# A change to a kernel

A Trainium2 kernel in raw Bass. Each change is traced through the code before it is run; then its result is given, and at the end why.

## The inputs

From the reference program:

~~~python
kernel_name = 'mk_xattn_ffn_d4_seqx_r8_2a48ef'
~~~

The reference program's inputs, by name, type and shape:

~~~text
x: float32 [4, 512, 128]
ctx_1024: float32 [4, 77, 128]
mask_Bx1xSxS2_bk1: bool [4, 1, 512, 77]
mask_BxS2_ik0: int32 [4, 77]
mask_1x1xSxS2_bk0: bool [1, 1, 512, 77]
L0_xattn_Wq: float32 [128, 128]
L0_xattn_bq: float32 [128]
L0_xattn_Wk: float32 [128, 128]
L0_xattn_bk: float32 [128]
L0_xattn_Wv: float32 [128, 128]
L0_xattn_bv: float32 [128]
L0_xattn_Wo: float32 [128, 128]
L0_xattn_bo: float32 [128]
L0_ffn_ln_gamma: float32 [128]
L0_ffn_ln_beta: float32 [128]
L0_ffn_gate_w: float32 [8, 128]
L0_ffn_w1: float32 [8, 256, 128]
L0_ffn_w2: float32 [8, 128, 256]
L1_xattn_q_w: float32 [128, 128]
L1_xattn_q_b: float32 [128]
L1_xattn_k_w: float32 [128, 128]
L1_xattn_k_b: float32 [128]
L1_xattn_v_w: float32 [128, 128]
L1_xattn_v_b: float32 [128]
L1_ffn_Wg: float32 [8, 128, 512]
L1_ffn_Wu: float32 [8, 128, 512]
L1_ffn_Wd: float32 [8, 512, 128]
L2_xattn_Wq: float32 [128, 128]
L2_xattn_Wk: float32 [128, 128]
L2_xattn_Wv: float32 [128, 128]
L2_xattn_Wo: float32 [128, 128]
L2_ffn_w1_shared: float32 [128, 512]
L2_ffn_w2_shared: float32 [512, 128]
L2_ffn_w1_routed: float32 [8, 128, 512]
L2_ffn_w2_routed: float32 [8, 512, 128]
L2_ffn_w_router: float32 [128, 8]
L3_xattn_gamma_media: float32 [128]
L3_xattn_beta_media: float32 [128]
L3_xattn_gamma_lat: float32 [128]
L3_xattn_beta_lat: float32 [128]
L3_xattn_Wq: float32 [128, 1024]
L3_xattn_bq: float32 [1024]
L3_xattn_Wkv: float32 [128, 2048]
L3_xattn_bkv: float32 [2048]
L3_xattn_Wo: float32 [1024, 128]
L3_xattn_bo: float32 [128]
L3_ffn_gate_w: float32 [128, 8]
L3_ffn_w1: float32 [8, 128, 512]
L3_ffn_w3: float32 [8, 128, 512]
L3_ffn_w2: float32 [8, 512, 128]
~~~

## The kernel

This version passes the check below. Parts that the changes do not touch are left out, as marked.

~~~python
import concourse.bass as bass
from concourse import mybir
from contextlib import ExitStack
B, S, D = 4, 512, 128
KC = 77
P = 128
NT = B * S // P
TB = 4
NB = NT // TB
EPS = 1e-5
NE = 8
H, HD = 16, 8
# ... lines 13 to 21 left out
LH, LD = 8, 128
KEYS = S + KC
KP = KC + 1
KW = S + KP
K0 = 296
NU = LH * NB
XS = 8
# ... lines 29 to 32 left out
BK = 256
NSTAT = NE
NDYN = 2 * B * S // BK - 1
NBLK = NSTAT + NDYN
CAP = B * S
RW = D + 2 * NE
SLOT_ROWS = 17 * 1024
FAR = 8192.0
RIN = 8
# ... lines 42 to 45 left out
def build(nc, x_in, ctx_t, ctx_rows, mask0, mask1, mask2, attn_w, cols, rows, gates,
# ... lines 47 to 53 left out
    with stack:
# ... lines 55 to 61 left out
        def bank(n, width=512):
            return psum[:, n * 512:n * 512 + width]
        def bcast(ap, n, at):
            ap = ap.unsqueeze(at)
            return ap.broadcast_to([n if d == at else size for d, size in enumerate(ap.shape)])
        x = sb("x", [P, NT, D])
        xn = sb("xn", [P, NT, D])
# ... lines 69 to 72 left out
        xh = sb("xh", [P, NB * KW], f32r)
# ... lines 74 to 76 left out
        def tiles(b):
            return slice(b * TB, (b + 1) * TB)
        def ycols(b):
            return slice(b * S, (b + 1) * S)
# ... lines 81 to 127 left out
        with ExitStack() as lives:
            shared = lives.enter_context(nc.sbuf_tensor("shared", [P, 3 * NT * P], f32))
        blocks_r = sb("blocks_r", [P, 2 * 3 * BK], f32r)
        blocks_f = sb("blocks_f", [P, 3 * NT * P - 2 * 3 * BK])
# ... lines 132 to 175 left out
        comb_dram = [nc.dram_tensor(f"comb_dram{n}", [NE, NT * P], f32, kind="Internal").ap() for n in range(3)]
# ... lines 177 to 184 left out
        crow = wraw[0:KC, 2048:2048 + B * D].rearrange("k (b d) -> k b d", b=B)
# ... lines 186 to 188 left out
        wqx = [qh[:, :], k3[:, 0:S], k3[:, S:2 * S]]
        wqxl = [ql[:, :], k3[:, 2 * S:3 * S], k3[:, 3 * S:4 * S]]
# ... lines 191 to 194 left out
        lessmean = [act_out[(b + 1) % 2][:].rearrange("p (t d) -> p t d", d=D) for b in range(NB)]
# ... lines 196 to 199 left out
        tok = sb("tok", [P, NT])
# ... lines 201 to 205 left out
        def parts_of(tensor, at):
            def part(width):
                ap = tensor[:, at[0]:at[0] + width]
                at[0] += width
                return ap
            return part
        part = parts_of(shared, [XS * KW + 2 * 512])
        sel = part(TB * 2 * NE).rearrange("p (t k e) -> p t k e", t=TB, k=2)
        spread_pos = part(TB * 2 * NE).rearrange("p (t k e) -> p t k e", t=TB, k=2)
        based = part(TB * NE).rearrange("p (t e) -> p t e", t=TB)
        pos = [part(TB * 2).bitcast(i32).rearrange("p (t k) -> p t k", t=TB) for s in range(2)]
        posf = part(TB * 2).rearrange("p (t k) -> p t k", t=TB)
        cnt = part(NE)
        nd = part(NE)
        cum = part(NE)
        part = parts_of(blocks_f, [0])
        rowin = [part(2 * RW).rearrange("p (c n) -> p c n", c=2) for s in range(RIN)]
        bxh = [blocks_r[:, s * BK:(s + 1) * BK] for s in range(3)]
        bxl = [blocks_r[:, (3 + s) * BK:(4 + s) * BK] for s in range(3)]
        yT = [part(BK) for s in range(2)]
        yrow = [part(BK) for s in range(3)]
        cmp7 = part(NE * 7).rearrange("p (e i) -> p e i", e=NE)
        cume = part(NE * NE).rearrange("p (e f) -> p e f", e=NE)
        full = part(NDYN * NE).rearrange("p (j e) -> p j e", e=NE)
        pick = part(NDYN * NE).rearrange("p (j e) -> p j e", e=NE)
        dyn = part(NDYN * NE).rearrange("p (j e) -> p j e", e=NE)
        blk_e, blk_i, blk_n, blk_r = [part(NDYN) for s in range(4)]
        rem = part(NBLK)
# ... lines 234 to 252 stand in the diff
        dve_step, pool_step = sem("dve_step"), sem("pool_step")
        mv_ready, xn_ready, r2_ready = sem("mv_ready"), sem("xn_ready"), sem("r2_ready")
        xT_ps, xh_done, xl_done = sem("xT_ps"), sem("xh_done"), sem("xl_done")
        yT_ps, x_added = sem("yT_ps"), sem("x_added")
        k_ps, k_free, kh_done, kl_done = sem("k_ps"), sem("k_free"), sem("kh_done"), sem("kl_done")
# ... lines 258 to 272 left out
        comb_stored = sems("comb_stored", NB)
# ... lines 274 to 286 left out
        rows_sent, y_sent = sems("rows_sent", 2), sems("y_sent", 3)
        bt_ps, bx_high, bx_ready, meta_ready = sem("bt_ps"), sem("bx_high"), sem("bx_ready"), sem("meta_ready")
        yt_done, yz_ps, yrow_done = sem("yt_done"), sem("yz_ps"), sem("yrow_done")
# ... lines 290 to 295 left out
        class Steps:
            def __init__(self, eng, s):
                self.eng, self.sem, self.n = eng, s, 0
            def link(self, ins):
                self.n += 1
                ins.then_inc(self.sem, 1)
                self.eng.wait_ge(self.sem, self.n)
# ... lines 303 to 307 left out
        def experts(name, index, route, w_dram, count, U, nf, gated, func, nth):
            f = Experts()
            f.name, f.index, f.route, f.w, f.E, f.U, f.nf, f.gated, f.func, f.nth = (
                name, index, route, w_dram, count, U, nf, gated, func, nth)
# ... lines 312 to 322 left out
            for s in range(U):
                f.w_before[s], f.cb_before[s] = weight_loads[s], route_loads[s]
                weight_loads[s] += len([e for e in range(count) if e % U == s])
                route_loads[s] += len([e for e in range(U, NE) if e % U == s]) if route is not None else 0
# ... lines 327 to 332 left out
            for s in range(f.NS):
                late = nf if route == 0 and s < U * NB else 0
# ... lines 335 to 338 left out
        F2 = experts("f2", 5, 1, f2, NE + 1, 3, 4, False, ACT.Silu, 2)
        FFNS = [F0, F1, F2]
        F3 = Experts()
        F3.index, F3.route, F3.nth, F3.NK, F3.end = 7, 2, 4, 2 * NBLK, 2 * NBLK + LAG
        F3.g_ready, F3.g_used, F3.u_ready, F3.hf_done = F1.g_ready, F1.g_used, F1.u_ready, F1.hf_done
# ... lines 344 to 350 stand in the diff
            return 16 * 2 * TB * n
        def results_sent(n):
            return 32 * n
        WIDE_NTH = 3
        def weights(f, e):
# ... lines 356 to 362 left out
        def turn_plan(f):
            plan = {}
            for b in range(NB):
# ... lines 366 to 369 left out
                if b == 0 and f is not F2:
                    place(plan, k + (2 if f.gated else 3), ("q", 0))
            return plan
        for f in FFNS:
# ... lines 374 to 376 left out
        def attention_plan(l):
            f = FFNS[l]
            plan = {}
            for b in range(B):
# ... lines 381 to 383 left out
                if f.route is not None and b < 2:
# ... lines 385 to 428 left out
        for f in FFNS:
# ... lines 430 to 458 left out
        def key_cols(b, t):
            return slice(b * KW + t * P, b * KW + (t + 1) * P) if t < 4 else slice(b * KW + S, b * KW + S + KC)
        def key_rows(t):
            return slice(0, P if t < 4 else KC)
        def queries_stacked(eng, nth, j):
            eng.wait_ge(qst_in[nth % 2][j], 16 * 6 * (nth // 2 + 1))
        def mask_of(l, t):
            return t if l == 0 else NT + t // TB if l == 1 else NT + TB + t % TB
        def weights_in(eng, f, e):
            eng.wait_ge(w_in[e % f.U], 16 * (f.w_before[e % f.U] + e // f.U + 1))
        def routes_in(eng, f, e, b):
            if e < f.U:
                eng.wait_ge(cb_first[b], 16 * sum(g.U for g in FFNS if g.route is not None and g.route <= f.route))
            else:
                eng.wait_ge(cb_in[e % f.U], 16 * (f.cb_before[e % f.U] + e // f.U))
# ... lines 474 to 483 stand in the diff
            sp.dma_start(ctxT[:], ctx_t).then_inc(ctx_loaded, 16)
            sp.dma_start(aw[:], attn_w).then_inc(ctx_loaded, 16)
            sp.dma_start(pcols[:], cols).then_inc(small_loaded, 16)
            sp.dma_start(prows[:, 0:2, :], bcast(rows[0:2, :], P, 0)).then_inc(small_loaded, 16)
            sp.dma_start(bo[:], rows[2:3, :].broadcast_to([P, D])).then_inc(small_loaded, 16)
            sp.dma_start(x[:], x_in.rearrange("b (t p) d -> p (b t) d", p=P)).then_inc(x_loaded, 16)
            sp.dma_start(m0u, mask0.rearrange("b o (t p) k -> p (b o t) k", p=P)).then_inc(mask_loaded, 16)
            sp.dma_start(m1i, bcast(mask1, P, 0)).then_inc(mask_loaded, 16)
# ... lines 492 to 505 left out
            def stack_queries(l, b):
# ... lines 507 to 510 left out
                elif l and b == 1:
                    sp.wait_ge(FFNS[l - 1].h_used, FFNS[l - 1].NK)
# ... lines 513 to 519 left out
            def load_weights(f, e):
                if e >= f.U:
                    sp.wait_ge(f.split, e - f.U + 1)
                elif f is F0:
# ... lines 524 to 526 left out
                else:
                    before = FFNS[FFNS.index(f) - 1]
                    sp.wait_ge(before.split, before.E)
                    if f is F1:
# ... lines 531 to 533 left out
            def store_routes(f, b):
                sp.wait_ge(combT_done, NB * f.route + b + 1)
                sp.dma_start(comb_dram[f.route][:, ycols(b)], combT(b)).then_inc(comb_stored[b], 16)
            def spread_routes(f, b):
                sp.wait_ge(comb_stored[b], 16 * (f.route + 1))
# ... lines 539 to 541 left out
            def feed(f):
# ... lines 543 to 545 left out
                if f.route is not None:
                    for b in range(early):
                        store_routes(f, b)
                    sp.wait_ge(pt_ready, 2 * NSTEP * (f.nth + 1))
# ... lines 550 to 553 left out
                for e in range(f.U, f.E):
                    if f.route is not None and e < NE:
                        sp.wait_ge(f.y_used, f.last_of[e - f.U] + 1)
                        sp.dma_start(combs[e % f.U], comb_dram[f.route][e:e + 1, :].broadcast_to([P, NT * P])
# ... lines 558 to 560 left out
                    if f is F1:
                        if e == f.U:
                            sp.wait_ge(pt_ready, 2 * NSTEP * (f.nth + 1))
# ... lines 564 to 566 left out
                if f is F1:
# ... lines 568 to 579 left out
            def load_block_weights(j, which):
                if j >= WS:
                    sp.wait_ge(F3.h_used, F3.before + 2 * (j - WS) + 2)
# ... lines 583 to 590 left out
            def load_block_rows(j, at):
                if j >= RIN:
                    sp.wait_ge(bt_ps, j - RIN + 1)
                    sp.wait_ge(meta_ready, j - RIN + 1)
                if j >= len(row_in):
                    sp.wait_ge(row_in[j % len(row_in)], row_landed(j - len(row_in)))
                sp.dma_start(rowin[j % RIN], slots_dram[at, :].rearrange("(c p) n -> p c n", c=2)
                             ).then_inc(row_in[j % len(row_in)], 16)
            def dynamic_rows(j):
                if j == NSTAT:
                    sp.wait_ge(tables, 2)
                at = sp.value_load(tab[0:1, 1, j - NSTAT:j - NSTAT + 1], min_val=0, max_val=NE * CAP - BK)
                load_block_rows(j, bass.ds(at, BK))
# ... lines 604 to 615 stand in the diff
                sp.wait_ge(xo_ready, 5 * (NU - 4))
                load_block_weights(5, 5)
# ... lines 618 to 623 stand in the diff
                for j in range(RIN):
                    load_block_rows(j, slice(j * CAP, j * CAP + BK))
                for j in range(NBLK):
                    if RIN <= j + RIN < NSTAT:
                        load_block_rows(j + RIN, slice((j + RIN) * CAP, (j + RIN) * CAP + BK))
                    elif j + RIN < NBLK:
                        dynamic_rows(j + RIN)
# ... lines 631 to 638 left out
            for l in range(3):
                for b in range(1, B):
                    stack_queries(l, b)
                feed(FFNS[l])
                if l < 2:
                    for e in range(FFNS[l + 1].U):
                        load_weights(FFNS[l + 1], e)
# ... lines 646 to 658 stand in the diff
            g = nc.gpsimd
            g.memset(nhalf[:], -0.5)
            g.memset(ident[:], 0.0)
            g.memset(identb[:], 0.0)
            g.iota(tok[:], [[P, NT]], base=0, channel_multiplier=1, allow_small_or_imprecise_dtypes=True)
            g.iota(bases[:], [[CAP, NE]], base=0, channel_multiplier=0, allow_small_or_imprecise_dtypes=True)
# ... lines 665 to 670 left out
            for w in (xh, xl):
# ... lines 672 to 713 left out
            def enter(n, b):
# ... lines 715 to 727 left out
                if n == 7:
# ... lines 729 to 731 left out
                    g.tensor_tensor(out=rowbuf[b % 2][:, :, 0:D], in0=lessmean[b], in1=bcast(rstd[:, c], D, 2),
                                    op=ALU.mult).then_inc(xn_ready, 1)
                    return
                st.link(g.tensor_tensor(out=dst, in0=x[:, c, :], in1=bcast(mv[:, c, 0], D, 2), op=ALU.subtract))
                g.tensor_tensor(out=dst, in0=dst, in1=bcast(rstd[:, c], D, 2), op=ALU.mult
# ... lines 737 to 740 left out
            def mask_keys(l, b):
                k = k3[0:KS, l * NG * B * KC:(l + 1) * NG * B * KC].bitcast(f32).rearrange(
                    "r (g b k) -> r g b k", g=NG, b=B)[:, :, b, :]
                g.tensor_tensor(out=kst[:, b], in0=bcast(k, HG, 2), in1=bcast(bcast(hm32[:], NG, 1), KC, 3),
                                op=ALU.mult).then_inc(kst_ready, 1)
            def split(f, e, parts=1):
# ... lines 747 to 751 left out
                elif f is F0:
# ... lines 753 to 755 left out
                else:
                    before = FFNS[FFNS.index(f) - 1]
# ... lines 758 to 769 left out
            def send_rows(b, t):
                if t == 0:
                    pool.wait_ge(row_ready, b + 1)
                    pool.wait_ge(pos_ready, b + 1)
                    pool.wait_ge(xn_ready, NB * F3.index + b + 1)
                    if b == 0:
                        pool.wait_ge(slots_zero, 16)
                for k in range(2):
                    g.indirect_dma_start(
                        out=slots_dram, out_offset=bass.IndirectOffsetOnAxis(ap=pos[b % 2][:, t, k:k + 1], axis=0),
# ... lines 780 to 813 stand in the diff
                rsqrt(rstd2[KB, 0:B], cmv[:, :, 1], vpe[KB, 0:B], nhv[KB, 0:B], rtmp[KB, 0:B], nhalf[KB, 0:B])
                for b in range(B):
                    ins = g.tensor_scalar(crow[:, b, :], crow[:, b, :], cmv[:, b, 0:1], rstd2[KB, b:b + 1],
                                          ALU.subtract, ALU.mult)
                ins.then_inc(med_ready, 1)
# ... lines 819 to 825 left out
            for b in range(NB):
                pool.wait_ge(xn_ready, b + 1)
                xb = x[:, tiles(b), :]
                g.tensor_tensor(out=xb, in0=xb, in1=bcast(bo[:], TB, 1), op=ALU.add).then_inc(bo_added, 1)
# ... lines 830 to 832 left out
            for l in range(3):
                f = FFNS[l]
# ... lines 835 to 843 left out
                for e in range(f.U, f.E):
                    split(f, e)
                    if f is F1:
                        split_ahead(e - f.U)
                if f is F1:
# ... lines 849 to 860 left out
            enter(7, 3)
            for t in range(TB):
                send_rows(3, t)
            block_meta(0)
            block_meta(1)
# ... lines 866 to 872 stand in the diff
            def x_high(n, b, src):
                act.wait_ge(xT_ps, NB * n + b + 1)
                a.activation(xh[:, xcol(b)], src, ACT.Copy).then_inc(xh_done, 1)
            def x_turned(b):
                act.wait_ge(xT_ps, NB * F3.index + b + 1)
                if b:
                    act.wait_ge(lg_ps, NB * F3.route + b)
                a.activation(xcT, bank(7), ACT.Copy).then_inc(xh_done, 1)
            def x_high_wide(b):
                act.wait_ge(xg_ready, b + 1)
                a.activation(xh[:, xcol(b)], xg[b % 2], ACT.Copy).then_inc(xh_done, 1)
            def q_high(l, b, src):
# ... lines 885 to 890 left out
                else:
                    ins = a.activation(qh[:], src, ACT.Copy)
                ins.then_inc(qh_done, 1)
            def route_exp(f, b):
                act.wait_ge(lsub_ready, NB * f.route + b + 1)
                a.activation(lexp[:, tiles(b), :], lsub[:, tiles(b), :], ACT.Exp).then_inc(lexp_ready, 1)
            def route_copy(f, b, src):
                act.wait_ge(combT_ps, NB * f.route + b + 1)
                if b >= 2:
                    act.wait_ge(comb_stored[b - 2], 16 * (f.route + 1))
                elif f.route:
                    act.wait_ge(comb_stored[b + 2], 16 * f.route)
                a.activation(combT(b), src[0:NE, :], ACT.Copy).then_inc(combT_done, 1)
            def setup_round(r):
                for j in range(3):
# ... lines 906 to 908 left out
                    a.activation(xwT[:, j * 512:(j + 1) * 512], bank(j), ACT.Copy).then_inc(xwT_done, 1)
                for j, w in enumerate((ah, bh)):
                    act.wait_ge(ab_ps, 2 * r + j + 1)
                    a.activation(w[:, r * 512:(r + 1) * 512], bank(4 + 2 * r + j), ACT.Copy,
                                 scale=1.0 if j else LD ** -0.5).then_inc(ab_hi, 1)
            for l in range(3):
                act.wait_ge(k_free, l + 1)
                a.activation(kh[:, l, :], kf, ACT.Copy).then_inc(kh_done, 1)
                if l == 0:
                    act.wait_ge(ctx_loaded, 32)
                    for i, c in enumerate((0, 4, 7)):
                        ins = a.activation(wqh[:, i * P:(i + 1) * P], aw[:, c * P:(c + 1) * P], ACT.Copy)
# ... lines 921 to 931 left out
            def attention(l):
# ... lines 933 to 939 left out
                def copy_pT(k):
# ... lines 941 to 943 left out
                    a.activation(pT[k % 4], bank(4 + k % 2, NCH * P)[0:CH, :], ACT.Copy).then_inc(pt_done, 1)
                def copy_oT(t):
# ... lines 946 to 948 left out
                    a.activation(oT[t % 2], bank(7)[:, 0:P], ACT.Copy).then_inc(ot_done, 1)
# ... lines 950 to 953 left out
                for n in range(NSTEP + 2):
# ... lines 955 to 974 left out
                    if l == 0 and n == 8:
                        act.wait_ge(med_f, 1)
                        a.activation(xh[:].rearrange("p (b k) -> p b k", b=B)[:, :, S:KEYS],
                                     med[:].rearrange("p (b k) -> p b k", b=B), ACT.Copy).then_inc(med_hi, 1)
                return copy_oT
            def feed(f, copy_oT):
# ... lines 981 to 994 left out
                def high(k):
# ... lines 996 to 1001 left out
                    a.activation(hh[k % 4], h_bank(f, k), ACT.Copy).then_inc(f.hh_done, 1)
# ... lines 1003 to 1026 left out
            def wide_high(item):
# ... lines 1028 to 1033 left out
                else:
# ... lines 1035 to 1041 left out
                    a.activation(vo[half % 2][0][r, t * 512:(t + 1) * 512], bank(7)[r, :], ACT.Copy).then_inc(voh_done, 1)
            def wide_result(b):
                act.wait_ge(xo_ready, 5 * LH * (b + 1))
                if 1 <= b <= 2:
                    act.wait_ge(yT_ps, NB * WIDE_NTH + b)
                    act.wait_ge(xT_ps, NB * F3.index + b)
                    act.wait_ge(xn_ready, NB * F3.index + b)
                a.activation(wide_out[b], bank(4), ACT.Identity, bias=ycol[:]).then_inc(xo_done, 1)
            def wide():
# ... lines 1051 to 1061 left out
                def turned(k):
# ... lines 1063 to 1066 left out
                    a.activation(hh[k % 4][r, :], bank(5 + k % 2)[r, :], ACT.Copy).then_inc(xt_hi, 1)
                for n in range(SLOTS + TURN):
                    if n >= TURN:
                        turned(n - TURN)
                    if score_tile(n) is not None:
# ... lines 1072 to 1079 left out
                    for what, b in WPLAN.get(n - 2, []):
                        if what == "l":
                            route_exp(F3, b)
                    if n >= ATTEND and (n - ATTEND) % (5 * LH) == 5 * LH - 1:
                        wide_result((n - ATTEND) // (5 * LH))
            def blocks():
                f = F3
                def block_high(j):
                    act.wait_ge(bt_ps, j + 1)
                    if j >= 3:
                        act.wait_ge(f.u_ready, f.before + 2 * (j - 3) + 2)
                    a.activation(bxh[j % 3], bank(4, BK), ACT.Copy).then_inc(bx_high, 1)
                def weigh(j):
                    act.wait_ge(yz_ps, j + 1)
                    act.wait_ge(meta_ready, j + 1)
                    if j >= 3:
# ... lines 1096 to 1102 stand in the diff
                        act.wait_ge(f.hf_done, f.before + k - 1)
                    a.activation(act_out[k % 2][:], bank(k % 2), ACT.Silu).then_inc(f.g_used, 1)
                def high(k):
                    act.wait_ge(f.hf_done, f.before + k + 1)
                    if k >= 4:
                        act.wait_ge(f.h_used, f.before + k - 3)
                    a.activation(hh[k % 4], bank((2, 3, 5)[k % 3]), ACT.Copy).then_inc(f.hh_done, 1)
                act.wait_ge(xn_ready, NB * F3.index + NB)
# ... lines 1111 to 1121 left out
            for l in range(3):
# ... lines 1123 to 1125 left out
                if l == 1:
                    a.dma_start(slots_dram.rearrange("n c -> (n c)").rearrange("(p r c) -> p r c", p=P, c=D),
                                bcast(bo, SLOT_ROWS * RW // (P * D), 1)).then_inc(slots_zero, 16)
                feed(FFNS[l], copy_oT)
            wide()
            wide_result(3)
# ... lines 1132 to 1140 stand in the diff
            st = Steps(dve, dve_step)
            def tile_stats(t):
                v.bn_stats(stats[:, t, :], x[:, t, :])
            def batch_stats(b):
                for t in range(b * TB, (b + 1) * TB):
                    ins = v.bn_aggr(mv[:, t, :], stats[:, t, :])
                ins.then_inc(mv_ready, 1)
            def x_low(n, b, src):
                dve.wait_ge(xh_done, NB * n + b + 1)
                v.tensor_tensor(xl[:, xcol(b)], src, xh[:, xcol(b)].bitcast(f32), ALU.subtract).then_inc(xl_done, 1)
            def x_scale(b):
# ... lines 1152 to 1154 left out
                v.tensor_scalar(xg[b % 2], bank(7), xc[:, 3 * LH + 3:3 * LH + 4],
                                xc[:, 3 * LH + 4:3 * LH + 5], ALU.mult, ALU.add).then_inc(xg_ready, 1)
            def add_back(f_nth, b, src):
                dve.wait_ge(yT_ps, NB * f_nth + b + 1)
                xb = x[:, tiles(b), :]
                v.tensor_tensor(xb, xb, src.rearrange("p (t d) -> p t d", d=D), ALU.add).then_inc(x_added, 1)
                dve.wait_ge(x_added, NB * f_nth + b + 1)
# ... lines 1162 to 1165 left out
                if f_nth == WIDE_NTH:
                    dve.wait_ge(mv_ready, NB * F3.index + b + 1)
                    v.tensor_tensor(lessmean[b], xb, bcast(mv[:, tiles(b), 0], D, 2), ALU.subtract).then_inc(mean_off, 1)
            def q_low(l, b, src):
                dve.wait_ge(qh_done, B * l + b + 1)
                if l < 2:
                    ins = v.scalar_tensor_tensor(ql[:], src, pcols[:, 2 * l:2 * l + 1], qh[:].bitcast(f32),
                                                 ALU.add, ALU.subtract)
# ... lines 1174 to 1176 left out
            def rank_routes(f, b, src):
                r, c = f.route, tiles(b)
                dve.wait_ge(lg_ps, NB * r + b + 1)
                if f is F3:
                    dve.wait_ge(r2_ready, NB + b + 1)
                    lg = logits[:, c, :]
                    v.tensor_tensor(lg, src[:, 0:TB * NE].rearrange("p (t e) -> p t e", e=NE),
                                    bcast(rstd2[:, c], NE, 2), ALU.mult).then_inc(lg_used, 1)
# ... lines 1185 to 1191 left out
                ins = v.tensor_tensor(lg, lg, lq, ALU.add)
                ins.then_inc(lg_used, 1)
                dve.wait_ge(lg_used, NB * r + b + 1)
                if r == 0:
                    dve.wait_ge(r2_ready, b + 1)
                    st.link(v.tensor_tensor(lg, lg, bcast(rstd2[:, c], NE, 2), ALU.mult))
                    st.link(v.tensor_tensor(lg, lg, bcast(gbias[:], TB, 1), ALU.add))
                order_routes(f, b)
            def order_routes(f, b):
                c = tiles(b)
                lg = logits[:, c, :]
                st.link(v.tensor_reduce(lmax[:, c], lg, AX.X, ALU.max))
                v.tensor_tensor(lsub[:, c, :], lg, bcast(lmax[:, c], NE, 2), ALU.subtract).then_inc(lsub_ready, 1)
                mine, other = bcast(lg, NE, 3), bcast(lg, NE, 2)
                st.link(v.tensor_tensor(tied, other, mine, ALU.is_equal))
                st.link(v.tensor_tensor(tied, tied, bcast(tri[:], TB, 1), ALU.mult))
                st.link(v.tensor_tensor(above, other, mine, ALU.is_gt))
                st.link(v.tensor_tensor(above, above, tied, ALU.add))
                st.link(v.tensor_reduce(rank[:, c, :], above, AX.X, ALU.add))
                if f is F3:
                    v.tensor_scalar(mkb[:, c, :], rank[:, c, :], 2.0, None, ALU.is_lt).then_inc(mask_ready, 1)
                    for k in range(2):
                        v.tensor_scalar(sel[:, :, k, :], rank[:, c, :], float(k), None, ALU.is_equal)
                st.link(v.tensor_scalar(rank[:, c, :], rank[:, c, :], 2.0, None, ALU.is_lt))
            def weigh_routes(f, b):
                r, c = f.route, tiles(b)
# ... lines 1218 to 1220 left out
                st.link(v.tensor_reduce(wsum[:, c], lexp[:, c, :] if r == 0 else cb, AX.X, ALU.add))
                st.link(v.reciprocal(wsum[:, c], wsum[:, c]))
                if f is not F3:
                    v.tensor_tensor(cb, cb, bcast(wsum[:, c], NE, 2), ALU.mult).then_inc(comb_ready, 1)
                    return
# ... lines 1226 to 1233 stand in the diff
                if b >= 2:
                    dve.wait_ge(rows_sent[b % 2], batches_sent(b // 2))
                st.link(v.tensor_tensor(based, bank(7)[:, 0:TB * NE].rearrange("p (t e) -> p t e", e=NE),
                                        bcast(bases[:], TB, 1), ALU.add))
                if b == 3:
                    v.tensor_copy(cnt, bank(7)[:, TB * NE:TB * NE + NE])
                st.link(v.tensor_tensor(spread_pos, sel, bcast(based, 2, 2), ALU.mult))
                st.link(v.tensor_reduce(posf, spread_pos, AX.X, ALU.add))
                v.tensor_copy(pos[b % 2], posf).then_inc(pos_ready, 1)
            def block_tables():
                st.link(v.tensor_copy(rem[:, 0:NSTAT], cnt))
                def validity(j):
                    n = j.stop - j.start
                    st.link(v.tensor_tensor(valid[:, j, :], bcast(cols2[:], n, 1), bcast(rem[:, j], 2, 2), ALU.is_lt))
                    return v.tensor_scalar(away[:, j, :], valid[:, j, :], -FAR, FAR, ALU.mult, ALU.add)
                validity(slice(0, NSTAT)).then_inc(tables, 1)
                for i in range(7):
                    ins = v.tensor_scalar(cmp7[:, :, i], cnt, float(BK * (i + 1)), None, ALU.is_gt)
                st.link(ins)
                st.link(v.tensor_reduce(nd, cmp7, AX.X, ALU.add))
                st.link(v.tensor_tensor(cume, ltri[:], bcast(nd, NE, 1), ALU.mult))
                st.link(v.tensor_reduce(cum, cume, AX.X, ALU.add))
                st.link(v.tensor_tensor(full, bcast(cum, NDYN, 1), bcast(steps[:], NE, 2), ALU.is_le))
                st.link(v.tensor_reduce(blk_e, full, AX.X, ALU.add))
                st.link(v.tensor_tensor(pick, full, bcast(nd, NDYN, 1), ALU.mult))
                st.link(v.tensor_reduce(blk_i, pick, AX.X, ALU.add))
                st.link(v.tensor_tensor(blk_i, steps[:], blk_i, ALU.subtract))
                st.link(v.tensor_scalar(blk_i, blk_i, float(BK), float(BK), ALU.mult, ALU.add))
                st.link(v.tensor_scalar(blk_r, blk_e, float(CAP), None, ALU.mult))
                st.link(v.tensor_tensor(dyn, bcast(bases[:], NDYN, 1), bcast(blk_r, NE, 2), ALU.is_equal))
                st.link(v.tensor_tensor(pick, dyn, bcast(cnt, NDYN, 1), ALU.mult))
                st.link(v.tensor_reduce(blk_n, pick, AX.X, ALU.add))
                st.link(v.tensor_tensor(rem[:, NSTAT:NBLK], blk_n, blk_i, ALU.subtract))
                st.link(v.tensor_tensor(blk_r, blk_r, blk_i, ALU.add))
                st.link(v.tensor_scalar(tab[:, 0, :], blk_e, float(NE - 1), None, ALU.min))
                st.link(v.tensor_scalar(tab[:, 1, :], blk_r, float(NE * CAP - BK), None, ALU.min))
                validity(slice(NSTAT, NBLK)).then_inc(tables, 1)
# ... lines 1271 to 1273 left out
            for l, c in enumerate((0, 2, None)):
# ... lines 1275 to 1277 left out
                if c is None:
# ... lines 1279 to 1284 left out
                v.tensor_tensor(vall[:, l, :].rearrange("k (b d) -> k b d", b=B),
                                bank(2 * l + 1)[0:KC, :].rearrange("k (b d) -> k b d", b=B),
                                bcast(prows[0:KC, l, :], B, 1), ALU.add).then_inc(v_done, 1)
# ... lines 1288 to 1332 left out
            def attention(l):
# ... lines 1334 to 1343 left out
                def shift(n):
# ... lines 1345 to 1353 left out
                    v.tensor_tensor(shifted[t % 2][:, g, :].rearrange("p g (h k) -> p g h k", h=HG),
                                    s4, bcast(top, KC, 3), ALU.subtract).then_inc(s_used, 1)
# ... lines 1356 to 1365 left out
                def update(t):
# ... lines 1367 to 1374 left out
                    v.tensor_tensor(x[:, t, :], x[:, t, :], y, ALU.add).then_inc(x_upd, 1)
# ... lines 1376 to 1394 left out
                for n in range(NSTEP + 2):
# ... lines 1396 to 1410 left out
                    for what, b in APLAN[l].get(n - 1, []):
# ... lines 1412 to 1417 left out
                        elif what == "m":
                            dve.wait_ge(med_ps, 1)
                            v.tensor_scalar(med[:], bank(ring_bank(l, ("m", 0)), B * KC),
                                            xc[:, 3 * LH + 1:3 * LH + 2], xc[:, 3 * LH + 2:3 * LH + 3],
                                            ALU.mult, ALU.add).then_inc(med_f, 1)
# ... lines 1423 to 1514 left out
            def wide_low(item):
                what, k = item
                if what == "q":
                    dve.wait_ge(wqh_done, k + 1)
                    v.scalar_tensor_tensor(wqxl[k % 3], bank(7), qcol[:, k % LH:k % LH + 1],
                                           wqx[k % 3].bitcast(f32), ALU.add, ALU.subtract).then_inc(wq_ready, 1)
# ... lines 1521 to 1526 left out
            def wide():
# ... lines 1528 to 1541 left out
                for n in range(SLOTS + TURN):
# ... lines 1543 to 1556 left out
                    for what, b in WPLAN.get(n, []):
                        if what in ("q", "v"):
                            wide_low((what, b))
                        elif what == "back":
                            add_back(F2.nth, b, bank(7))
                        elif what == "x":
                            x_scale(b)
                        elif what == "y":
                            add_back(WIDE_NTH, b, bank(7))
                    for what, b in WPLAN.get(n - 3, []):
                        if what == "l":
                            weigh_routes(F3, b)
            def blocks():
                f = F3
# ... lines 1571 to 1599 left out
            for l in range(3):
                feed(FFNS[l], attention(l))
            wide()
            add_back(WIDE_NTH, 3, bank(7))
            rank_routes(F3, 3, bank(7))
            weigh_routes(F3, 3)
# ... lines 1606 to 1619 stand in the diff
            def mm3(dst, lh, ll, rh, rl, start=True, stop=True):
                mm(dst, ll, rh, start=start, stop=False)
                mm(dst, lh, rl, start=False, stop=False)
                return mm(dst, lh, rh, start=False, stop=stop)
            released = {7: (ab_lo, 4)}
# ... lines 1625 to 1628 left out
            def turn_x(n, b, dst):
# ... lines 1630 to 1633 left out
                for t in range(TB):
                    src = lessmean[b][:, t, :] if n == 7 else xn[:, b * TB + t, :]
# ... lines 1636 to 1640 left out
            def turn_back(f, b):
                dst = use7(x_added, NB * f.nth + b + 1)
# ... lines 1643 to 1647 left out
            def queries(l, b, dst):
                pe.wait_ge(xl_done, NB * 2 * l + b + 1)
                w = slice(l * P, (l + 1) * P)
                mm3(dst, wqh[:, w], wql[:, w], xh[:, xcol(b)], xl[:, xcol(b)]).then_inc(q_ps, 1)
            def route_logits(f, b, dst):
                if f is F3:
                    pe.wait_ge(xh_done, NB * f.index + b + 1)
                    for t in range(TB):
                        ins = mm(dst[:, t * NE:(t + 1) * NE], xcT[:, t * P:(t + 1) * P], gw[:, f.route, :],
# ... lines 1657 to 1660 left out
                r = f.route
                for t in range(TB):
                    tk = slice(b * KW + t * P, b * KW + (t + 1) * P)
                    o = t * 2 * NE
                    mm(dst[:, o:o + 2 * NE], xh[:, tk], ghl[:, r, :], start=True, stop=False)
                    ins = mm(dst[:, o:o + NE], xl[:, tk], gh[:, r, :], start=False, stop=True)
                ins.then_inc(lg_ps, 1)
            def turn_routes(f, b, dst):
                pe.wait_ge(comb_ready, NB * f.route + b + 1)
# ... lines 1670 to 1742 left out
            def attention(l):
                f, lo = FFNS[l], (0 if l == 0 else 1)
                def ring(item):
                    r = RING[l][item]
                    if r >= 2:
# ... lines 1748 to 1756 left out
                        elif what == "l":
                            pe.wait_ge(lg_used, NB * f.route + k + 1)
                        elif what == "c":
                            pe.wait_ge(combT_done, NB * f.route + k + 1)
# ... lines 1761 to 1784 left out
                def turn(k):
# ... lines 1786 to 1790 left out
                    elif k == 0 and l:
                        pe.wait_ge(FFNS[l - 1].y_used, FFNS[l - 1].NS)
# ... lines 1793 to 1820 left out
                if l:
                    pe.wait_ge(FFNS[l - 1].h_ready, FFNS[l - 1].NK)
# ... lines 1823 to 1866 left out
            def feed(f, tail):
                l = f.nth
                def first_up(k):
# ... lines 1870 to 1878 left out
                    elif k == 3:
                        pe.wait_ge(lg_used, NB * f.route + 3)
# ... lines 1881 to 1885 left out
                def up(k):
# ... lines 1887 to 1901 left out
                    if f.gated:
# ... lines 1903 to 1905 left out
                        mm3(h_bank(f, k), hi[:, w], lo[:, w], xh[:, xcol(b)], xl[:, xcol(b)]).then_inc(f.u_ready, 1)
# ... lines 1907 to 1955 left out
            def wide_project(item):
                what, k = item
                if what == "q":
# ... lines 1959 to 1962 left out
                    mm3(dst, ah[:, w], al[:, w], xh[:, c], xl[:, c]).then_inc(wq_ps, 1)
                else:
# ... lines 1965 to 1969 left out
                    mm3(dst[key_rows(t), :], xh[:, c], xl[:, c], bh[:, w], bl[:, w]).then_inc(vo_ps, 1)
# ... lines 1971 to 2171 left out
~~~

## The check

Each version is built for the chip and then run in the instruction-level simulator with its race detector on. The run must end, and the outputs must be finite and agree with the reference within bounds. A version can fail by a data race, a semaphore race, a deadlock, NaN or inf, wrong values, a read of memory that it has not written, or a refusal by the build. The simulator fills memory that was never written with NaN and refuses most reads of bytes that still belong to an earlier tile.

## Change 1, to the kernel above

~~~diff
--- before.py
+++ after.py
@@ -234,19 +234,17 @@
         valid = part(NBLK * 2).rearrange("p (j c) -> p j c", c=2)
         away = part(NBLK * 2).rearrange("p (j c) -> p j c", c=2)
         tab = part(2 * NDYN).bitcast(i32).rearrange("p (w j) -> p w j", w=2)
-        picked = part(2 * 2 * NE).rearrange("p (c w e) -> p c w e", c=2, w=2)
-        wid = [part(4).rearrange("p (c w) -> p c w", c=2) for s in range(4)]
+        picked = part(2 * NE).rearrange("p (c e) -> p c e", c=2)
+        wid = [part(2) for s in range(4)]
         idf = part(2)
         idx = [part(2).bitcast(i32) for s in range(4)]
         slots_dram = nc.dram_tensor("slots_dram", [SLOT_ROWS, RW], f32, kind="Internal").ap()
-        y_dram = nc.dram_tensor("y_dram", [2 * CAP, D], f32, kind="Internal").ap()
         w3_dram = nc.dram_tensor("w3_dram", [NE, P, 2 * LW], f32, kind="Internal").ap()
         w3raw, w3hi, w3lo = shared[:, 0:LW], shared[:, LW:2 * LW].bitcast(f32r), shared[:, 2 * LW:3 * LW].bitcast(f32r)
         w3slot = [(w3late[:, K3LIVE + 2 * s * LW:K3LIVE + (2 * s + 1) * LW],
                    w3late[:, K3LIVE + (2 * s + 1) * LW:K3LIVE + (2 * s + 2) * LW]) for s in range(4)]
         w3slot += [(abkb[:, 2 * s * LW:(2 * s + 1) * LW], abkb[:, (2 * s + 1) * LW:(2 * s + 2) * LW]) for s in range(3)]
         w3slot += [(wh[:, 0:LW], wl[:, 0:LW])]
-        ysum = [xn[:, :, :].rearrange("p t d -> p (t d)"), xh[:, 0:NT * D].bitcast(f32)]
         x_loaded, ctx_loaded, small_loaded = sem("x_loaded"), sem("ctx_loaded"), sem("small_loaded")
         mask_loaded, late_loaded, out_stored, consts = (
             sem("mask_loaded"), sem("late_loaded"), sem("out_stored"), sem("consts"))
@@ -344,7 +342,6 @@
         F3.hh_done, F3.h_ready, F3.h_used = F1.hh_done, F1.h_ready, F1.h_used
         F3.before = F1.NK
         row_in, rows_before = cb_first, 16 * sum(f.U for f in FFNS if f.route is not None)
-        y_in, y_before = comb_stored, 16 * len([f for f in FFNS if f.route is not None])
         def row_landed(j):
             return rows_before + 16 * (j // len(row_in) + 1)
         def batches_sent(n):
@@ -474,10 +471,7 @@
         def all_results_sent(eng):
             for r in range(3):
                 eng.wait_ge(y_sent[r], results_sent(len(range(r, NBLK, 3))))
-        def load_results(eng, b, k):
-            eng.dma_start(ysum[k][:, ycols(b)].rearrange("p (t d) -> p t d", d=D),
-                          y_dram[k * CAP + b * S:k * CAP + (b + 1) * S, :].rearrange("(t p) d -> p t d", p=P)
-                          ).then_inc(y_in[b], 16)
+        out_rows = out.rearrange("b s d -> (b s) d")
         block = stack.enter_context(nc.Block())
         @block.sync
         def _(sp):
@@ -604,12 +598,17 @@
             def dynamic_weights(j):
                 e = sp.value_load(tab[0:1, 0, j - NSTAT:j - NSTAT + 1], min_val=0, max_val=NE - 1)
                 load_block_weights(j, bass.ds(e, 1))
+            def store_residual(b):
+                sp.wait_ge(x_added, NB * WIDE_NTH + b + 1)
+                sp.dma_start(out[b].rearrange("(t p) d -> p t d", p=P), x[:, tiles(b), :]).then_inc(out_stored, 16)
             def early_weights():
                 sp.wait_ge(w3_stored, 32 * NE)
                 sp.wait_ge(slots_zero, 16)
                 sp.wait_ge(F2.h_used, F2.NK)
                 for e in range(4):
                     load_block_weights(e, e)
+                for b in range(NB - 1):
+                    store_residual(b)
                 sp.wait_ge(wq_ps, NU)
                 sp.wait_ge(vo_ps, 5 * 2 * NB)
                 load_block_weights(4, 4)
@@ -618,6 +617,7 @@
                 load_block_weights(6, 6)
                 sp.wait_ge(xo_ready, 5 * NU)
                 load_block_weights(7, 7)
+                store_residual(NB - 1)
             def blocks():
                 for half in range(2):
                     sp.wait_ge(rows_sent[half], batches_sent(NB // 2))
@@ -646,13 +646,8 @@
                     stack_queries(l + 1, 0)
             early_weights()
             blocks()
+            sp.wait_ge(out_stored, 16 * NB)
             all_results_sent(sp)
-            for b in range(NB):
-                load_results(sp, b, 0)
-            for b in range(NB):
-                sp.wait_ge(x_added, NB * F3.nth + b + 1)
-                sp.dma_start(out[b].rearrange("(t p) d -> p t d", p=P), x[:, tiles(b), :]).then_inc(out_stored, 16)
-            sp.wait_ge(out_stored, 16 * NB)
         @block.gpsimd
         def _(pool):
             st = Steps(pool, pool_step)
@@ -780,34 +775,35 @@
                         in_=rowbuf[b % 2][:, t, :], in_offset=None).then_inc(rows_sent[b % 2], 16)
             def block_meta(j):
                 pool.wait_ge(row_in[j % len(row_in)], row_landed(j))
-                w = wid[j % 4]
+                w, fields = wid[j % 4], rowin[j % RIN][:, :, D:D + NE]
                 if j < NSTAT:
-                    fields = rowin[j % RIN][:, :, D:RW].rearrange("p c (w e) -> p c w e", w=2)
                     if j == 0:
                         pool.wait_ge(tables, 1)
-                    st.link(g.tensor_copy(w, fields[:, :, :, j]))
+                    g.tensor_copy(w, fields[:, :, j])
                 else:
                     if j == NSTAT:
                         pool.wait_ge(tables, 2)
-                    fields = rowin[j % RIN][:, :, D:RW].rearrange("p c (w e) -> p c w e", w=2)
-                    st.link(g.tensor_tensor(picked, fields, bcast(bcast(dyn[:, j - NSTAT, :], 2, 1), 2, 1), ALU.mult))
+                    st.link(g.tensor_tensor(picked, fields, bcast(dyn[:, j - NSTAT, :], 2, 1), ALU.mult))
                     for n in (4, 2):
-                        st.link(g.tensor_tensor(picked[:, :, :, 0:n], picked[:, :, :, 0:n], picked[:, :, :, n:2 * n],
-                                                ALU.add))
-                    st.link(g.tensor_tensor(w, picked[:, :, :, 0], picked[:, :, :, 1], ALU.add))
-                st.link(g.tensor_tensor(idf, w[:, :, 1], valid[:, j, :], ALU.mult))
+                        st.link(g.tensor_tensor(picked[:, :, 0:n], picked[:, :, 0:n], picked[:, :, n:2 * n], ALU.add))
+                    g.tensor_tensor(w, picked[:, :, 0], picked[:, :, 1], ALU.add)
+                st.link(g.tensor_tensor(idf, rowin[j % RIN][:, :, D + NE], valid[:, j, :], ALU.mult))
                 st.link(g.tensor_tensor(idf, idf, away[:, j, :], ALU.add))
                 if j >= 4:
                     pool.wait_ge(y_sent[(j - 4) % 3], results_sent((j - 4) // 3 + 1))
                 g.tensor_copy(idx[j % 4], idf).then_inc(meta_ready, 1)
-            def send_results(j):
+            def add_results(j):
                 pool.wait_ge(meta_ready, j + 1)
+                if j == 0:
+                    pool.wait_ge(out_stored, 16 * NB)
+                else:
+                    pool.wait_ge(y_sent[(j - 1) % 3], results_sent((j - 1) // 3 + 1))
                 for c in range(2):
                     pool.wait_ge(yrow_done, 2 * j + c + 1)
                     g.indirect_dma_start(
-                        out=y_dram, out_offset=bass.IndirectOffsetOnAxis(ap=idx[j % 4][:, c:c + 1], axis=0),
+                        out=out_rows, out_offset=bass.IndirectOffsetOnAxis(ap=idx[j % 4][:, c:c + 1], axis=0),
                         in_=yrow[j % 3][:, c * P:(c + 1) * P], in_offset=None,
-                        bounds_check=2 * CAP - 1, oob_is_err=False).then_inc(y_sent[j % 3], 16)
+                        bounds_check=CAP - 1, oob_is_err=False, compute_op=ALU.add).then_inc(y_sent[j % 3], 16)
             def context_norm():
                 pool.wait_ge(cmv_ready, 1)
                 KB = slice(0, KC)
@@ -866,7 +862,7 @@
             for j in range(NBLK):
                 if j + 2 < NBLK:
                     block_meta(j + 2)
-                send_results(j)
+                add_results(j)
         @block.scalar
         def _(act):
             a = nc.scalar
@@ -1096,7 +1092,7 @@
                         act.wait_ge(y_sent[j % 3], results_sent(j // 3))
                     for c in range(2):
                         w = slice(c * P, (c + 1) * P)
-                        a.activation(yrow[j % 3][:, w], bank(4)[:, w], ACT.Copy, scale=wid[j % 4][:, c, 0:1]).then_inc(yrow_done, 1)
+                        a.activation(yrow[j % 3][:, w], bank(4)[:, w], ACT.Copy, scale=wid[j % 4][:, c:c + 1]).then_inc(yrow_done, 1)
                 def func(k):
                     act.wait_ge(f.g_ready, f.before + k + 1)
                     if k >= 2:
@@ -1132,9 +1128,6 @@
             x_turned(3)
             route_exp(F3, 3)
             blocks()
-            all_results_sent(act)
-            for b in range(NB):
-                load_results(a, b, 1)
         @block.vector
         def _(dve):
             v = nc.vector
@@ -1226,8 +1219,7 @@
                 if b >= 2:
                     dve.wait_ge(rows_sent[b % 2], batches_sent(b // 2))
                 fields = rowbuf[b % 2]
-                v.scalar_tensor_tensor(fields[:, :, D + NE:RW], sel[:, :, 1, :], float(CAP), bcast(tok[:, c], NE, 2),
-                                       ALU.mult, ALU.add)
+                v.tensor_copy(fields[:, :, D + NE:RW], bcast(tok[:, c], NE, 2))
                 v.tensor_tensor(fields[:, :, D:D + NE], cb, bcast(wsum[:, c], NE, 2), ALU.mult).then_inc(row_ready, 1)
             def place_rows(b):
                 dve.wait_ge(cnt_ps, b + 1)
@@ -1606,14 +1598,6 @@
             place_rows(3)
             block_tables()
             blocks()
-            for b in range(NB):
-                dve.wait_ge(y_in[b], y_before + 32)
-                xb = x[:, tiles(b), :]
-                for k in range(2):
-                    ins = v.tensor_tensor(xb, xb, ysum[k][:, ycols(b)].rearrange("p (t d) -> p t d", d=D), ALU.add)
-                    if k == 0:
-                        st.link(ins)
-                ins.then_inc(x_added, 1)
         @block.tensor
         def _(pe):
             mm = nc.tensor.matmul
~~~

### Trace

**Step 1. The hunks in order.**
- `picked` shrinks from 32 to 16 columns and each `wid[s]` from 4 to 2. `y_dram` and `ysum` go.
- `y_in`, `y_before` and `load_results` go. `out_rows` is `out` seen as [(b s), d].
- SP gains `store_residual(b)`: it waits on `x_added`, writes `out[b]` from `x` and adds 16 to `out_stored`. Three calls follow the first four block weights, one follows weight 7.
- The SP tail becomes a wait for `out_stored` 64, then `all_results_sent`.
- `block_meta` takes weights from D:D+NE and the token from column D+NE. The write of `w` loses its link.
- `add_results` scatters with `compute_op=ALU.add` into `out_rows`, bound CAP-1, with new waits.
- ACT's scale operand becomes `wid[j % 4][:, c:c + 1]`. ACT's final loads go.
- DVE writes plain `tok` into the row field, and the final sum into `x` goes.

**Step 2. Shapes.** `rowin[...][:, :, D:D + NE]` is [128, 2, 8], and `fields[:, :, j]` is [128, 2], matching `w`. In the dynamic branch `bcast(dyn[:, j - NSTAT, :], 2, 1)` unsqueezes at 1, giving [128, 2, 8]. The loop folds 8 to 4 to 2 columns, then `w` = column 0 + column 1: all eight are summed. `rowin[...][:, :, D + NE]` is [128, 2], like `valid[:, j, :]`. The scale operand is [128, 1] in SBUF. On DVE `bcast(tok[:, c], NE, 2)` is [128, 4, 8], which equals `fields[:, :, D + NE:RW]` since RW = D + 16. No operand touches PSUM from Pool.

**Step 3. Does the index name the right row?** `tok` is iota with step P=128 over t and 1 per partition, so tok[p, t] = 128t + p. For batch b the columns are 4b..4b+3, giving 512b + 128(t mod 4) + p. That is the row of `out_rows`, and `store_residual` uses "(t p) d" for the same tile, so both agree. Valid slot: away = -8192 + 8192 = 0, idx = tok ≤ 2047. Invalid slot: the field is finite filler from `bo`, times 0, plus 8192; this exceeds CAP-1 = 2047 and is dropped by `oob_is_err=False`. An unused dynamic block has `blk_e` = 8, `dyn` all zero, `blk_n` = 0, so `rem` is not positive and every row drops. Index values are right.

**Step 4. Can one accumulate name a row twice, or two in flight meet?** The Trainium skill's DMA page says that duplicates in one accumulating scatter lose additions, and that an accumulate beside another access of the same bytes loses writes. A block belongs to one expert, and `sel` for k=0 and k=1 matches ranks 0 and 1, two different experts. A token thus stands once per expert, so the 256 rows of a block are distinct, across c=0 and c=1 as well. Those two DMAs may overlap, but on disjoint 512-byte rows. A checker that took an indirect write as the whole tensor would already object to the old scatters into `y_dram`, which had no wait between c=0 and c=1 either; how it treats the read half of an accumulate is not shown.

**Step 5. Blocks against each other.** The same token appears in two blocks.
- j=0 waits `out_stored` 64.
- j=1 waits y_sent[0] ≥ 32, both DMAs of block 0.
- j=2 waits y_sent[1] ≥ 32.
- j=11 waits y_sent[10%3=1] ≥ 32·(3+1) = 128: blocks 1, 4, 7, 10 use that semaphore, 2·16 each, so 128 is exactly all of them.
- j=22 waits y_sent[0] ≥ 32·8 = 256: blocks 0,3,...,21 are eight.

The wait stands before both DMAs of j, on the issuing queue. Each value is the full count of everything issued on that semaphore, so no partial increments from a later DMA can fill it. The chain is serial.

**Step 6. Residual store.** Are the stored values final? `add_back` runs with f_nth 0..3, four increments each, ending at 16. `store_residual(0)` waits 13, (2) waits 15, (3) waits 16. After `add_back(WIDE_NTH, b)` the printed code writes x tile b only in the removed tail; `lessmean` only reads it. So x is unchanged and the store races with nothing visible. `out_stored` gets 4·16 = 64 and both SP and Pool wait for the total. The DMA writes all of `out` before the first accumulate reads it, so no NaN from unwritten rows.

**Step 7. Can the added SP waits deadlock?** SP stops for x_added 15 before weights 4 to 7. That count comes from DVE's "y" items in `wide()`, whose visible inputs are PE and ACT. Weights 4 to 7 go to `w3slot` for the blocks phase only. The old SP already stood there waiting for `wq_ps` NU and `xo_ready` 5·28 and 5·32, also wide-phase events. `store_residual(3)` needs `add_back(WIDE_NTH, 3)`, which DVE runs straight after `wide()`. SP then reaches `blocks()` and its row loads. Pool's wait on `out_stored` needs only these stores. Pool at j waits for its own earlier DMAs; ACT's `weigh(j)` waits blocks up to j-3. No cycle appears.

**Step 8. The lost link on `w`.** ACT reads `wid` after `meta_ready` j+1, which is raised by the later `g.tensor_copy(idx...)`. Each Q7 core finishes its share of one instruction before starting the next, and completion needs all eight cores; linked instructions also stand between. Hence `w` has landed. `context_norm` relies on the same, incrementing only on its last write. `idf` no longer depends on `w`, so no read-after-write is left unlinked: the last `picked` fold is linked before `w` reads it.

**Step 9. Does the missing link expose `idf`?** Block 0's `g.tensor_copy(idx[0], idf)` reads `idf`; block 1's copy of `w` no longer drains, then `idf` is rewritten. This is write-after-read on one queue and the same partitions, each core taking instructions in order. DVE has a similar pair: the unlinked `sel` reads of `rank`, then the write of `rank`, which also reads `rank`. The order holds.

**Step 10. Reuse.** Rewriting `wid[j % 4]` for block m comes after `add_results(m-3)`, which waited `yrow_done` 2(m-3)+2, past ACT's read for m-4. `idx` waits y_sent for m-4. `rowin` reloads wait `meta_ready`, raised after both reads. `yrow` reuse still waits `results_sent(j // 3)`.

**Step 11. Legality and the tail.** Accumulate is allowed only from GpSimd, and it is issued there; source and accumulation are fp32 (the dtype line of `out` is not shown). SP ends on y_sent for all 23 blocks, so results land before the end. Users of `x_added` above 16 were only in removed blocks, as far as printed.

**Step 12. Weighing.** No fault was found. The riskiest new access is the read-modify-write of `out_rows`; it is closed by `pool.wait_ge(out_stored, 16 * NB)` and `pool.wait_ge(y_sent[(j - 1) % 3], ...)`, with distinct tokens inside a block. What remains is how the race detector treats the c=0 and c=1 accumulates. The forecast is a pass.

Verdict before the run: it passes the check (chance of passing: 83 in 100).

### Result

The version failed with a data race.

~~~text
RaceCondition: Single-core race (core 0)
WRITE(blocks_f) without proper synchronization with prior op READ(blocks_f) which is Pool instruction #669, but this WRITE is only synchronized with Pool instructions through #668.
Prior Instruction I-2397 :  PL TensorCopy wait:S[pool_step]>=306 out=[dt.int32@blocks_f_set+4295:[[4608, 128], [1, 2]]] in=[dt.float32@blocks_f_set+4293:[[4608, 128], [1, 2]]]  update:S[meta_ready]++1
Current Instruction I-2400 :  PL TensorTensor out=[dt.float32@blocks_f_set+4293:[[4608, 128], [1, 2]]] in=[dt.float32@blocks_f_set+424:[[4608, 128], [144, 2]], dt.float32@blocks_f_set+4149:[[4608, 128], [1, 2]]] op=AluOpType.mult  update:S[pool_step]++1
~~~

## Why change 1 failed

Another version passed the same check. Against the failing version:

~~~diff
--- before.py
+++ after.py
@@ -779,14 +779,16 @@
                 if j < NSTAT:
                     if j == 0:
                         pool.wait_ge(tables, 1)
-                    g.tensor_copy(w, fields[:, :, j])
+                    st.link(g.tensor_copy(w, fields[:, :, j]))
                 else:
                     if j == NSTAT:
                         pool.wait_ge(tables, 2)
                     st.link(g.tensor_tensor(picked, fields, bcast(dyn[:, j - NSTAT, :], 2, 1), ALU.mult))
                     for n in (4, 2):
                         st.link(g.tensor_tensor(picked[:, :, 0:n], picked[:, :, 0:n], picked[:, :, n:2 * n], ALU.add))
-                    g.tensor_tensor(w, picked[:, :, 0], picked[:, :, 1], ALU.add)
+                    st.link(g.tensor_tensor(w, picked[:, :, 0], picked[:, :, 1], ALU.add))
+                if j:
+                    pool.wait_ge(meta_ready, j)
                 st.link(g.tensor_tensor(idf, rowin[j % RIN][:, :, D + NE], valid[:, j, :], ALU.mult))
                 st.link(g.tensor_tensor(idf, idf, away[:, j, :], ALU.add))
                 if j >= 4:
~~~

The message names the pair. `g.tensor_copy(idx[j % 4], idf)` of one block reads `idf`. The next block writes `idf` with `st.link(g.tensor_tensor(idf, rowin[j % RIN][:, :, D + NE], valid[:, j, :], ALU.mult))`. The input offset 424 is 288 + 136, column D + NE of `rowin[1]`, so the pair is `block_meta(0)` and `block_meta(1)`.

In the static branch the change left `g.tensor_copy(w, fields[:, :, j])` without its link. No own-engine wait follows the `idx` copy (#669), and the last covering wait reaches #668. The passing kernel linked that copy of `w`; its `pool_step` wait also covered #669. The dynamic branch is covered by the linked `picked` product.

The rule, from the message: a Pool write over bytes an earlier Pool instruction reads needs a wait or an explicit drain covering that read. The restored link on the static `w` copy likely suffices, as it did before. `if j: pool.wait_ge(meta_ready, j)` waits for the `idx` copy itself. Either really orders the pair; which one alone passes is not run.

On a chip only the checker objects. Both operands start at the same partition, so each Q7 core overwrites only what it read itself, and the Trainium skill's GPSIMD page says a core starts the next instruction after finishing its share; its warning concerns different cores.

The trace in hindsight. Step 9 went wrong. It found the exact pair, "Block 0's `g.tensor_copy(idx[0], idf)` reads `idf`", saw that the copy of `w` no longer drains, then closed it with "The order holds". That is an argument about the chip; it was assumed that the race detector grants Pool the same order.

The support offered was a DVE pair on `rank`, which is no equal pair: its write also reads `rank`, while the write of `idf` does not read `idf`. The printed code gave the warning: before the change, a linked instruction stood between the `idx` copy and the `idf` write in both branches of `block_meta`, and the diff removed it in the static one only.

Step 8 asked what the missing link does to `w`, and its answer survives: linked `idf` instructions precede `meta_ready`. Step 12 placed the remaining risk in the c=0 and c=1 accumulates; the passing version keeps those unchanged. The recounts of step 5 (128 at j=11, 256 at j=22) hold.

To carry over. When a link is dropped from a Pool instruction, list every earlier Pool read and write that its wait also covered, across loop trips, and find another wait or an explicit drain before each rewrite of those bytes and before each later read of the written ones. For the race detector, same-core order on Pool did not replace that wait here.
